# A change to a kernel

A Trainium2 kernel in raw Bass. Each change is traced through the code before it is run; then its result is given, and at the end why.

## The inputs

The reference program's inputs, by name, type and shape:

~~~text
x: float32 [2, 1024, 256]
ctx_1024: float32 [2, 64, 256]
mask_BxS2_bf1: bool [2, 64]
mask_SxS2_bk1: bool [1024, 64]
mask_BxSxS2_ik1: int32 [2, 1024, 64]
g_xattn: float32 [4]
g_ffn: float32 [4]
L0_xattn_Wq: float32 [256, 256]
L0_xattn_bq: float32 [256]
L0_xattn_Wk: float32 [256, 256]
L0_xattn_bk: float32 [256]
L0_xattn_Wv: float32 [256, 256]
L0_xattn_bv: float32 [256]
L0_xattn_Wo: float32 [256, 256]
L0_xattn_bo: float32 [256]
L0_xattn_gamma: float32 [256]
L0_xattn_beta: float32 [256]
L0_ffn_Wr: float32 [256, 8]
L0_ffn_br: float32 [8]
L0_ffn_W1: float32 [8, 256, 1024]
L0_ffn_b1: float32 [8, 1024]
L0_ffn_W2: float32 [8, 1024, 256]
L0_ffn_b2: float32 [8, 256]
L1_xattn_Wq: float32 [256, 256]
L1_xattn_bq: float32 [256]
L1_xattn_Wk: float32 [256, 256]
L1_xattn_bk: float32 [256]
L1_xattn_Wv: float32 [256, 256]
L1_xattn_bv: float32 [256]
L1_xattn_Wo: float32 [256, 256]
L1_xattn_bo: float32 [256]
L1_ffn_Wg: float32 [8, 256, 1024]
L1_ffn_Wu: float32 [8, 256, 1024]
L1_ffn_Wd: float32 [8, 1024, 256]
L2_xattn_Wq: float32 [256, 256]
L2_xattn_Wk: float32 [256, 256]
L2_xattn_Wv: float32 [256, 256]
L2_xattn_wq_h: float32 [256, 16]
L2_xattn_bq_h: float32 [16]
L2_xattn_wk_h: float32 [256, 16]
L2_xattn_bk_h: float32 [16]
L2_xattn_wv_h: float32 [256, 16]
L2_xattn_bv_h: float32 [16]
L2_xattn_Wo: float32 [256, 256]
L2_ffn_router_w: float32 [8, 256]
L2_ffn_w1: float32 [8, 256, 1024]
L2_ffn_b1: float32 [8, 1024]
L2_ffn_w2: float32 [8, 1024, 256]
L2_ffn_b2: float32 [8, 256]
L3_xattn_wq_kernel: float32 [256, 256]
L3_xattn_wq_bias: float32 [256]
L3_xattn_wk_kernel: float32 [256, 256]
L3_xattn_wk_bias: float32 [256]
L3_xattn_wv_kernel: float32 [256, 256]
L3_xattn_wv_bias: float32 [256]
L3_xattn_wo_kernel: float32 [256, 256]
L3_xattn_wo_bias: float32 [256]
L3_ffn_gate_w: float32 [256, 8]
L3_ffn_gate_b: float32 [8]
L3_ffn_w1: float32 [8, 256, 1024]
L3_ffn_b1: float32 [8, 1024]
L3_ffn_w2: float32 [8, 1024, 256]
L3_ffn_b2: float32 [8, 256]
~~~

## The kernel

This version passes the check below. Parts that the changes do not touch are left out, as marked.

~~~python
from contextlib import ExitStack
import numpy as np
import concourse.bass as bass
from concourse import mybir
ALU = mybir.AluOpType
ACT = mybir.ActivationFunctionType
AX = mybir.AxisListType
F32 = mybir.dt.float32
F32R = mybir.dt.float32r
BF16 = mybir.dt.bfloat16
U8 = mybir.dt.uint8
I32 = mybir.dt.int32
U32 = mybir.dt.uint32
P = 128
B, SEQ, D = 2, 1024, 256
S2 = 64
T = B * SEQ
NT = T // P
TB = NT // B
KD = D // P
GROUP = 4
GT = GROUP * P
NG = NT // GROUP
# ... lines 24 to 27 left out
E = 8
F = 1024
FC = F // P
# ... lines 31 to 39 stand in the diff
IR = {0: 256, 2: 384, 3: 384}
TOPK = {0: 1, 2: 1, 3: 2}
# ... lines 42 to 45 left out
PIECE = 1024
def build(nc, a, out, subs):
    with ExitStack() as ctx:
        def sb(name, shape, dt=F32, stack=ctx):
            return stack.enter_context(nc.sbuf_tensor(name, shape, dt))
        def sem(name):
            return ctx.enter_context(nc.semaphore(name))
        xs = sb("xs", [P, NT, D])
        lnx = sb("lnx", [P, NT, D])
        xT = sb("xT", [P, KD, T])
        ident = sb("ident", [P, P])
# ... lines 57 to 61 left out
        zero = sb("zero", [P, 1])
        primer = sb("primer", [P, 8])
        gates = sb("gates", [P, 8])
        gates_raw = sb("gates_raw", [P, 8])
        ctx_sb = sb("ctx_sb", [P, D])
        ctxT = sb("ctxT", [P, KD, P])
        bn = sb("bn", [P, NT, 6])
        st_sum, st_dif, st_m2, st_sq, st_var, st_std, st_rstd, st_mean = (
# ... lines 70 to 77 stand in the diff
        b1c = sb("b1c", [P, 4, E * FC])
        b2c = sb("b2c", [P, 4, E * KD])
        tri = sb("tri", [P, P], BF16)
        ones_b = sb("ones_b", [P, P], BF16)
        mask_b = sb("mask_b", [P, NT, E], BF16)
# ... lines 83 to 102 left out
        y_tok = {l: nc.dram_tensor(f"y_tok{l}", (TOPK[l] * T, D), F32, kind="Internal").ap() for l in TOPK}
# ... lines 104 to 143 left out
        with ExitStack() as a0_mem:
# ... lines 145 to 157 left out
            q_inv = asb("q_inv", [P, 2, KD, GT])
            q_o = asb("q_o", [P, KD, GT])
        xTh = sb("xTh", [P, KD, T], F32R)
        xTl = sb("xTl", [P, KD, T], F32R)
        h_act = sb("h_act", [P, 2, GT])
# ... lines 163 to 168 stand in the diff
        const_done, gates_done = sem("const_done"), sem("gates_done")
        ctx_tr, ctxT_done = sem("ctx_tr"), sem("ctxT_done")
        bn_done, var_done, std_done, ln_done = sem("bn_done"), sem("var_done"), sem("std_done"), sem("ln_done")
        tr_done, xt_done, xl_done = sem("tr_done"), sem("xt_done"), sem("xl_done")
        x_done, link_s, out_done = sem("x_done"), sem("link_s"), sem("out_done")
        a0_kv, a0_kmin, a0_kexp, a0_k, a0_kvcopy = (
            sem(f"a0_{n}") for n in ("kv", "kmin", "kexp", "k", "kvcopy"))
        a0_q, a0_r, a0_add, a0_den, a0_t, a0_num, a0_o, a0_proj, a0_res, a0_beta, a0_xb, a0_gam, std_ln = (
# ... lines 177 to 185 stand in the diff
            sem(f"m_{n}") for n in ("ptr", "pta", "ptd", "av", "rs", "oh", "otr", "ot", "proj", "bo"))
        m_tab = sem("m_tab")
        in_moe, zeroed = sem("in_moe"), sem("zeroed")
        r_logits, r_sub, r_exp, r_mask, r_rank, r_idx = (sem(f"r_{n}") for n in ("logits", "sub", "exp", "mask", "rank", "idx"))
        r_item, r_code, r_hot, r_tok, ln_kept = sem("r_item"), sem("r_code"), sem("r_hot"), sem("r_tok"), sem("ln_kept")
        x_tr, x_hi, x_lo, y_out, y_tr, y_copied = (
            sem(n) for n in ("x_tr", "x_hi", "x_lo", "y_out", "y_tr", "y_copied"))
        m_act, y_half = sem("m_act"), sem("y_half")
        x_in = [sem("x_in0"), sem("x_in1")]
# ... lines 195 to 200 stand in the diff
            return v
        block = ctx.enter_context(nc.Block())
        x_dram = a["x"].rearrange("b (t p) d -> p (b t) d", p=P)
# ... lines 204 to 210 stand in the diff
            if name in COUNTS:
                PIECES[name], _, CHUNKS[name], EXPERTS[name] = at
                at = [x + y for x, y in zip(at, COUNTS[name])]
        LOADS, at = {}, [0, 0, 0, 0]
# ... lines 215 to 221 stand in the diff
            before = [b for b in MOE if b < l]
            MC[f"ffn{l}"] = sum(ITEMS[b] * FC for b in before)
            FETCHED[l] = sum(TOPK[b] for b in before + [l])
            HOT[l] = NG * sum(TOPK[b] for b in before)
            ROW_MOVES[l] = [sum((ITEMS[b] + 1 - s) // 2 * (IR[b] // P) for b in before) for s in range(2)]
        PRIMED = 4
        WAT = {layer: i + 1 for i, layer in enumerate(l for l in (0, 1, 2, 3) if f"attn{l}" in subs)}
        MASKS = {layer: i + 1 for i, layer in enumerate(l for l in (1, 2, 3) if f"attn{l}" in subs)}
        N = {name: i for i, name in enumerate(subs)}
        @block.sync
        def _(sp):
# ... lines 233 to 239 left out
            def load_moe():
# ... lines 241 to 244 left out
                sp.dma_start(rb[:, 0, :], row(a["L0_ffn_br"], E)).then_inc(in_moe, 16)
                sp.dma_start(rb[:, 3, :], row(a["L3_ffn_gate_b"], E)).then_inc(in_moe, 16)
            def zero_outputs():
# ... lines 248 to 255 stand in the diff
                    sp.wait_ge(w_lo, PIECES[f"ffn{layer}"] + 4 * u + q + 1)
                    if q < 2:
                        sp.dma_start(wraw[:, q, :], w1.rearrange("e (k p) f -> e k p f", p=P)[e, q]).then_inc(w_in[q], 16)
                    else:
                        sp.dma_start(wraw[:, q, :].rearrange("p (c d) -> p c d", c=4),
# ... lines 261 to 266 left out
            def moe(layer):
# ... lines 268 to 278 left out
                for g in range(NG):
                    for c in range(TOPK[layer]):
                        dst = lnx if c == 0 else y_second
                        sp.dma_start(dst[:, g * GROUP:(g + 1) * GROUP, :], rows[c][:, g * GROUP:(g + 1) * GROUP, :]).then_inc(fetched[g], 16)
            def load_wat(n):
                if n > 0:
                    before = max(l for l in range(n) if f"attn{l}" in N)
# ... lines 286 to 295 left out
            def load_vectors(layer, n):
                sp.wait_ge(x_done, NT * n)
                for i, v in enumerate(("bv", "bo")):
                    sp.dma_start(brow[:, i, :], row(a[f"L{layer}_{v}"], D)).then_inc(in_bias, 16)
                for i, v in enumerate(("bq", "bk")):
                    sp.dma_start(bcol[:, KD * i:KD * (i + 1)], a[f"L{layer}_{v}"]).then_inc(in_bias, 16)
                if layer == 1:
                    sp.dma_start(mask8[:, 0:B, :], a["mask_BxS2_bf1"].rearrange("(o b) s -> o b s", o=1).to_broadcast([P, B, S2])).then_inc(in_mask, 16)
# ... lines 304 to 319 stand in the diff
                sp.dma_start(bh[:, :], a["attn2_bias"]).then_inc(in_a2, 16)
                sp.dma_start(bvh[:, :], row(a["L2_xattn_bv_h"], HD)).then_inc(in_a2, 16)
                sp.dma_start(mask8[:, :, :], a["mask_SxS2_bk1"].rearrange("(t p) s -> p t s", p=P)).then_inc(in_mask, 16)
            if "ffn0" in N:
# ... lines 324 to 326 left out
            if "ffn0" in N:
# ... lines 328 to 330 left out
                load_vectors(1, N["attn1"])
# ... lines 332 to 337 stand in the diff
            for layer in (2, 3):
                if layer == 3 and "attn3" in N:
                    load_vectors(3, N["attn3"])
                if f"ffn{layer}" in N:
                    sp.wait_ge(w_lo, PRIMED + PIECES[f"ffn{layer}"])
# ... lines 343 to 355 left out
        def _(pool):
# ... lines 357 to 384 left out
            pool.memset(primer[:, 5:6], 0.0).then_inc(y_out, PRIMED)
# ... lines 386 to 394 stand in the diff
            pool.tensor_scalar(brow0[:, 3:5, :], brow0[:, 3:5, :], gates[:, 0:1], None, ALU.mult).then_inc(a0_beta, 1)
# ... lines 396 to 400 left out
            def mha(layer, m, n):
# ... lines 402 to 413 left out
                for i in range(NT):
                    pool.tensor_tensor(xs[:, i, :], xs[:, i, :], brow[:, 2, :], ALU.add).then_inc(m_bo, 1)
                with pool.Fori(0, NT, 2) as i:
                    for j in range(2):
# ... lines 418 to 437 stand in the diff
                def lower(u, q):
                    pool.wait_ge(w_hi, PIECES[name] + 4 * u + q + 1)
                    pool.tensor_tensor(wlo[:, u % 2, q, :], wraw[:, q, :], whi[:, u % 2, q, :].bitcast(F32), ALU.subtract).then_inc(w_lo, 1)
# ... lines 441 to 463 left out
                for e in range(items):
# ... lines 465 to 474 left out
                    if low:
                        lower(e + 1, 3)
                scatter(items - 1)
            if "ffn0" in N:
                moe(0)
# ... lines 480 to 486 stand in the diff
                    pool.tensor_copy(ctxD[:, :, :, r, :], ctxT[:, :, :].rearrange("p k (b s) -> p k b s", b=B)).then_inc(a2_pool, 1)
# ... lines 488 to 495 left out
        def _(pe):
            def mm(out_, lhsT, rhs, start, stop):
                return pe.matmul(out_, lhsT, rhs, start=start, stop=stop)
# ... lines 499 to 517 left out
            def attn0():
# ... lines 519 to 527 left out
                def query(s):
# ... lines 529 to 531 left out
                    blk = slice(s * GT, (s + 1) * GT)
# ... lines 533 to 584 left out
            def mha(layer, m, n):
# ... lines 586 to 656 left out
                step(NT - 1, 1, ahead=False)
# ... lines 658 to 728 stand in the diff
                pe.wait_ge(in_moe, 16 * 11)
                def router(g):
                    pe.wait_ge(xt_done, NG * n + g + 1)
# ... lines 732 to 747 left out
                used = IR[layer] // P * items
# ... lines 749 to 762 left out
                def up(e, s, f, start=False):
                    c = CHUNKS[name] + e * FC + f
                    if f == 0:
                        pe.wait_ge(w_lo, PRIMED + PIECES[name] + 4 * e + 2)
                        pe.wait_ge(x_lo, EXPERTS[name] + e + 1)
                    if not start or f >= 2:
                        pe.wait_ge(f_lo, c - 1)
                    w = slice(f * P, (f + 1) * P)
                    tok = slice(s * GT * 2, s * GT * 2 + cap)
                    o = ps[:, f % 2, 0:cap]
                    for k in range(KD):
                        mm(o, whi[:, s, k, w], xTh[:, k, tok], k == 0, False)
                        mm(o, whi[:, s, k, w], xTl[:, k, tok], False, False)
                        last = mm(o, wlo[:, s, k, w], xTh[:, k, tok], False, k == KD - 1)
                    last.then_inc(f_up, 1)
                def down(e, s, f):
                    c = CHUNKS[name] + e * FC + f
                    if f % 4 == 0:
                        pe.wait_ge(w_lo, PRIMED + PIECES[name] + 4 * e + 3 + f // 4)
                    pe.wait_ge(f_lo, c + 1)
                    if f == 0:
                        pe.wait_ge(y_out, PRIMED + EXPERTS[name] + e - 1)
                    for d in range(KD):
                        w = slice((f % 4) * D + d * P, (f % 4) * D + (d + 1) * P)
                        q = 2 + f // 4
                        o = ps[:, 2 + 2 * s + d, 0:cap]
                        mm(o, whi[:, s, q, w], h_hi[:, f % 4, 0:cap], f == 0, False)
                        mm(o, whi[:, s, q, w], h_lo[:, f % 4, 0:cap], False, False)
                        last = mm(o, wlo[:, s, q, w], h_hi[:, f % 4, 0:cap], False, f == FC - 1)
                    last.then_inc(f_used, 1)
# ... lines 793 to 889 left out
        def _(act):
# ... lines 891 to 897 left out
            def copy_turned(n, dst, wide=False):
                for g in range(NG):
                    act.wait_ge(tr_done, NG * n + g + 1)
                    act.activation(dst[:, :, g * GT:(g + 1) * GT], ps[:, (g if wide else g % 2) * 2:(g if wide else g % 2) * 2 + 2, :],
                                   ACT.Copy).then_inc(xt_done, 1)
# ... lines 903 to 910 left out
                def copy(g):
                    act.wait_ge(tr_done, g + 1)
                    act.activation(xT[:, :, g * GT:(g + 1) * GT], ps[:, 2 + g % 2 * 2:4 + g % 2 * 2, :], ACT.Copy).then_inc(xt_done, 1)
# ... lines 914 to 954 left out
            def mha(layer, m, n):
# ... lines 956 to 991 left out
                step(NT - 2, 0, queries=False)
# ... lines 993 to 1018 stand in the diff
                func = {0: ACT.Relu, 2: ACT.Gelu, 3: ACT.Relu}[layer]
                def weights_upper(u, s, q):
                    act.wait_ge(w_in[q], 16 * (LOADS[name][q] + u + 1))
                    act.activation(whi[:, s, q, :], wraw[:, q, :], ACT.Copy).then_inc(w_hi, 1)
# ... lines 1023 to 1089 left out
        def _(dve):
# ... lines 1091 to 1190 left out
            def mha(layer, m, n):
# ... lines 1192 to 1208 left out
                if layer == 1:
                    nb = B
                    src = mask8[:, 0:B, :]
                else:
                    nb = NT
                    src = mask32[:, :, :]
# ... lines 1215 to 1261 left out
                step(NT - 1, 1, ahead=False)
# ... lines 1263 to 1311 stand in the diff
                next_stats(n, NT - 1)
            def per_token(v, k=E):
                return v.unsqueeze(2).to_broadcast([P, NT, k])
# ... lines 1315 to 1415 left out
                def lower(e, f):
                    dve.wait_ge(f_hi, CHUNKS[name] + e * FC + f + 1)
                    dve.tensor_tensor(h_lo[:, f % 4, 0:cap], ps[:, f % 2, 0:cap], h_hi[:, f % 4, 0:cap].bitcast(F32), ALU.subtract).then_inc(f_lo, 1)
# ... lines 1419 to 1539 left out
    for layer, names in ((1, "L1_xattn_b{}"), (3, "L3_xattn_w{}_bias")):
# ... lines 1541 to 1544 left out
    for layer in (0, 1):
# ... lines 1546 to 1549 left out
    for layer, (router, w, b) in {0: ("L0_ffn_Wr", "W", "b"), 2: ("L2_ffn_router_w", "w", "b"), 3: ("L3_ffn_gate_w", "w", "b")}.items():
# ... lines 1551 to 1563 left out
~~~

## The check

Each version is built for the chip and then run in the instruction-level simulator with its race detector on. The run must end, and the outputs must be finite and agree with the reference within bounds. A version can fail by a data race, a semaphore race, a deadlock, NaN or inf, wrong values, a read of memory that it has not written, or a refusal by the build. The simulator fills memory that was never written with NaN and refuses most reads of bytes that still belong to an earlier tile.

## Change 1, to the kernel above

~~~diff
--- before.py
+++ after.py
@@ -31,9 +31,18 @@
 LN_EPS = 1e-5
 BIG = 3.0e38
 MASKED = {1: -10000.0, 2: -1.0e9, 3: -1.0e9}
-HALF = F // 2
-FH = HALF // P
-UNITS = 2 * E
+FH = 4
+QUARTER = F // 4
+UNITS = 4 * E
+PAIRED = 2 * GT
+UP = {n: i + 1 for i, n in enumerate(("g2", "g5", "u2", "u5", "g1", "u1", "g3", "g6", "u3", "u6", "g7", "u7", "g4", "u4"))}
+COPY = {n: i + 1 for i, n in enumerate(("g2", "g5", "u2", "u5", "g3", "u3"))}
+SUM = {n: i + 1 for i, n in enumerate(("g11", "u11", "g12", "u12", "g22", "u22"))}
+CHUNK = {n: i + 1 for i, n in enumerate(("11", "12", "22", "21"))}
+X_OPS = {n: i for i, n in enumerate(("21", "T1", "11", "22", "T2", "T3", "T4"))}
+W_OPS = {n: i for i, n in enumerate(("11", "12", "22", "S1", "S3", "S2", "S4"))}
+PRODUCTS = {1: ("11", "11"), 2: ("12", "21"), 3: ("S4", "22"), 4: ("22", "T4"), 5: ("S1", "T1"), 6: ("S2", "T2"), 7: ("S3", "T3")}
+UP_COLS, W_COLS = 7 * 2 * P, 7 * 2 * P + 2 * D
 SLOTS = 3 * P
 CAP = {0: 256, 2: 384, 3: 320}
 ITEMS = {0: T // 256 + E - 1, 2: E, 3: E}
@@ -70,8 +79,9 @@
             sb(n, [P, NT]) for n in ("st_sum", "st_dif", "st_m2", "st_sq", "st_var", "st_std", "st_rstd", "st_mean"))
         wat = sb("wat", [P, 4, KD, D])
         wraw = sb("wraw", [P, 4, PIECE])
-        whi = sb("whi", [P, 2, 4, PIECE], F32R)
-        wlo = sb("wlo", [P, 2, 4, PIECE], F32R)
+        wsplit = sb("wsplit", [P, 16 * PIECE], F32R)
+        whi = wsplit[:, 0:8 * PIECE].rearrange("p (s q w) -> p s q w", s=2, q=4)
+        wlo = wsplit[:, 8 * PIECE:16 * PIECE].rearrange("p (s q w) -> p s q w", s=2, q=4)
         ps = ctx.enter_context(nc.psum_tensor("ps", [P, 8, 512], F32))
         wr = sb("wr", [P, 4, KD, E])
         rb = sb("rb", [P, 4, E])
@@ -163,6 +173,19 @@
         h_32 = sb("h_32", [P, 2, GT])
         h_hi = sb("h_hi", [P, FH, GT], F32R)
         h_lo = sb("h_lo", [P, FH, GT], F32R)
+        pair_w = wsplit[:, 0:4 * W_COLS].rearrange("p (s h w) -> p s h w", s=2, h=2)
+        pair_up = [[pair_w[:, z, h, 0:UP_COLS].rearrange("p (o m w) -> p o m w", o=7, m=2) for h in range(2)] for z in range(2)]
+        pair_down = [[pair_w[:, z, h, UP_COLS:W_COLS].rearrange("p (i d) -> p i d", i=2) for h in range(2)] for z in range(2)]
+        pair_x_rest = wsplit[:, 4 * W_COLS:4 * W_COLS + 6 * PAIRED].rearrange("p (h o t) -> p h o t", h=2, o=3)
+        lnx_flat = lnx[:, :, :].rearrange("p t d -> p (t d)")
+        kept23 = lnx_flat[:, 0:PAIRED].rearrange("p (m t) -> p m t", m=2)
+        x_sums = lnx_flat[:, PAIRED:3 * PAIRED].rearrange("p (o t) -> p o t", o=4)
+        kept5 = lnx_flat[:, 3 * PAIRED:4 * PAIRED].rearrange("p (m t) -> p m t", m=2)
+        zero_row = lnx_flat[:, PAIRED:PAIRED + D]
+        raw_flat = wraw[:, :, :].rearrange("p q w -> p (q w)")
+        raw_up = [raw_flat[:, z * 6 * D:z * 6 * D + 4 * D].rearrange("p (m k i w) -> p m k i w", m=2, k=KD, i=2) for z in range(2)]
+        raw_down = [raw_flat[:, z * 6 * D + 4 * D:(z + 1) * 6 * D].rearrange("p (i d) -> p i d", i=2) for z in range(2)]
+        w_sums = raw_flat[:, 12 * D:16 * D].rearrange("p (o m w) -> p o m w", o=4, m=2)
         in_ctx, in_gate = sem("in_ctx"), sem("in_gate")
         in_x = [sem(f"in_x{g}") for g in range(NG)]
         in_wat, in_bias, in_mask = sem("in_wat"), sem("in_bias"), sem("in_mask")
@@ -177,9 +200,13 @@
             sem(f"a0_{n}") for n in
             ("q", "r", "add", "den", "t", "num", "o", "proj", "res", "beta", "xb", "gam", "ln"))
         w_in = [sem(f"w_in{q}") for q in range(4)]
-        w_hi, w_lo, w_used = sem("w_hi"), sem("w_lo"), sem("w_used")
-        f_up, f_act, f_h, f_hi, f_lo, f_used, f_yevac, f_back = (
-            sem(f"f_{n}") for n in ("up", "act", "h", "hi", "lo", "used", "yevac", "back"))
+        w_hi, w_lo = sem("w_hi"), sem("w_lo")
+        f_up, f_hi, f_lo, f_used, f_back = (sem(f"f_{n}") for n in ("up", "hi", "lo", "used", "back"))
+        p_raw = [sem("p_raw0"), sem("p_raw1")]
+        p_wsum, p_whi, p_wup, p_wdown = (sem(f"p_{n}") for n in ("wsum", "whi", "wup", "wdown"))
+        p_xsum, p_xhi, p_xlo = (sem(f"p_{n}") for n in ("xsum", "xhi", "xlo"))
+        p_up, p_copy, p_sum, p_act, p_h, p_hi, p_lo, p_down, p_y = (
+            sem(f"p_{n}") for n in ("up", "copy", "sum", "act", "h", "hi", "lo", "down", "y"))
         m_kv, m_kt, m_kblk, m_q, m_qt, m_s, m_min, m_max, m_sub, m_exp = (
             sem(f"m_{n}") for n in ("kv", "kt", "kblk", "q", "qt", "s", "min", "max", "sub", "exp"))
         m_ptr, m_pta, m_ptd, m_av, m_rs, m_oh, m_otr, m_ot, m_proj, m_bo = (
@@ -195,6 +222,16 @@
         y_st = [sem("y_st0"), sem("y_st1")]
         fetched = [sem(f"fetched{g}") for g in range(NG)]
         a2_pe, a2_act, a2_dve, a2_pool, in_a2 = (sem(f"a2_{n}") for n in ("pe", "act", "dve", "pool", "in"))
+        SLOT = {"11": 0, "12": 1, "21": 2, "22": 3}
+        BACK = (1, 2, 4, 5, 0, 3, 1, 2)
+        def x_block(kj, tp):
+            k, j = int(kj[0]) - 1, int(kj[1]) - 1
+            return xT[:, k, (2 * tp + j) * GT:(2 * tp + j + 1) * GT]
+        def x_operand(half, op, tp):
+            o, cols = X_OPS[op], slice(tp * GT, (tp + 1) * GT)
+            if o < 4:
+                return (xTh, xTl)[half][:, o // 2, o % 2 * PAIRED + tp * GT:o % 2 * PAIRED + (tp + 1) * GT]
+            return pair_x_rest[:, half, o - 4, cols]
         def row(v, n):
             return v.rearrange("(o n) -> o n", o=1).to_broadcast([P, n])
         def col(v):
@@ -204,7 +241,6 @@
         BIAS = {0: 96, 1: 64, 3: 64}
         bias_at = {0: 96, 1: 160, 3: 224}
         COUNTS = {f"ffn{l}": (4 * ITEMS[l], ITEMS[l], ITEMS[l] * FC, ITEMS[l]) for l in ITEMS}
-        COUNTS["ffn1"] = (3 * UNITS, UNITS, UNITS * NG * FH, 0)
         PIECES, CHUNKS, EXPERTS = {}, {}, {}
         at = [0, 0, 0, 0]
         for name in subs:
@@ -215,7 +251,7 @@
         for name in subs:
             if name in COUNTS:
                 LOADS[name] = list(at)
-                at = [x + COUNTS[name][1] * (q < 3 or name != "ffn1") for q, x in enumerate(at)]
+                at = [x + COUNTS[name][1] for x in at]
         MOE = [l for l in (0, 2, 3) if f"ffn{l}" in subs]
         FETCHED, MC, ROW_MOVES, HOT = {}, {}, {}, {}
         for l in MOE:
@@ -248,8 +284,8 @@
                 sp.wait_ge(zeroed, 1)
                 for l in (2, 3):
                     for h in range(TOPK[l]):
-                        sp.dma_start(y_tok[l].rearrange("(h p c) d -> h p (c d)", h=TOPK[l], p=P)[h],
-                                     lnx[:, :, :].rearrange("p t d -> p (t d)")).then_inc(zeroed, 16)
+                        sp.dma_start(y_tok[l].rearrange("(h p c) d -> h p c d", h=TOPK[l], p=P)[h],
+                                     zero_row.unsqueeze(1).to_broadcast([P, T // P, D])).then_inc(zeroed, 16)
             def expert_weights(layer, e, u, pieces=range(4)):
                 w1, w2 = a[f"L{layer}_w1"], a[f"L{layer}_w2"]
                 for q in pieces:
@@ -304,16 +340,22 @@
                 else:
                     sp.dma_start(mask32[:, :, :], a["mask_BxSxS2_ik1"].rearrange("b (t p) s -> p (b t) s", p=P)).then_inc(in_mask, 16)
             def stream_ffn1():
-                with sp.Fori(0, E) as e:
-                    for half in range(2):
-                        for q, src in enumerate((a["L1_ffn_Wg"], a["L1_ffn_Wu"], a["L1_ffn_Wd"])):
-                            sp.wait_ge(w_lo, PIECES["ffn1"] + 6 * e + 3 * half + q + 2)
-                            if q < 2:
-                                sp.dma_start(wraw[:, q, :].rearrange("p (k f) -> p k f", k=KD),
-                                             src.rearrange("e (k p) (h f) -> e h p k f", p=P, h=2)[e, half]).then_inc(w_in[q], 16)
-                            else:
-                                sp.dma_start(wraw[:, q, :].rearrange("p (c d) -> p c d", c=FH),
-                                             src.rearrange("e (h c p) d -> e h p c d", h=2, p=P)[e, half]).then_inc(w_in[q], 16)
+                def load_unit(e, quarter, z):
+                    for m, src in enumerate((a["L1_ffn_Wg"], a["L1_ffn_Wu"])):
+                        sp.dma_start(raw_up[z][:, m, :, :, :].rearrange("p k i w -> p k (i w)"),
+                                     src.rearrange("e (k p) (h f) -> e h p k f", p=P, h=4)[e, quarter]).then_inc(p_raw[z], 16)
+                    sp.dma_start(raw_down[z], a["L1_ffn_Wd"].rearrange("e (h i p) d -> e h p i d", h=4, p=P)[e, quarter]).then_inc(p_raw[z], 16)
+                if "ffn0" in N:
+                    sp.wait_ge(w_lo, PRIMED + PIECES["ffn0"] + COUNTS["ffn0"][0])
+                for u in range(2):
+                    load_unit(0, u, u)
+                for u in range(2, 4):
+                    sp.wait_ge(p_wdown, u - 1)
+                    load_unit(0, u, u % 2)
+                with sp.Fori(1, E) as e:
+                    for quarter in range(4):
+                        sp.wait_ge(p_wdown, 4 * e + quarter - 1)
+                        load_unit(e, quarter, quarter % 2)
             def load_attn2(n):
                 sp.wait_ge(x_done, NT * n)
                 sp.dma_start(wh[:, :, :, :], a["attn2_heads"].rearrange("i (k p) j -> p i k j", p=P)).then_inc(in_a2, 16)
@@ -332,6 +374,7 @@
             if "ffn1" in N:
                 stream_ffn1()
                 zero_outputs()
+                sp.wait_ge(p_wdown, UNITS)
             if "attn2" in N:
                 load_wat(2)
                 load_attn2(N["attn2"])
@@ -386,9 +429,7 @@
             for s in range(2):
                 pool.dma_start(primer[0:1, 3 + s:4 + s], a["g_ffn"].rearrange("(o n) -> o n", o=1)[:, s:s + 1]).then_inc(y_st[s], 16)
             pool.memset(primer[:, 0:1], 0.0).then_inc(w_lo, PRIMED)
-            pool.memset(primer[:, 1:2], 0.0).then_inc(w_used, 2)
             pool.memset(primer[:, 2:3], 0.0).then_inc(f_used, 1)
-            pool.memset(primer[:, 6:7], 0.0).then_inc(f_yevac, 1)
             pool.wait_ge(in_bias, bias_at[0])
             pool.wait_ge(gates_done, 1)
             pool.tensor_scalar(nbcol0[:, :], bcol0[:, :], -1.0, None, ALU.mult).then_inc(a0_beta, 1)
@@ -418,20 +459,47 @@
                         pool.wait_ge(m_max, NT * m + i + j + 1)
                         pool.tensor_tensor(sc[:, j, :, :], sc[:, j, :, :], smax[:, j, :].unsqueeze(2).to_broadcast([P, H, S2]),
                                            ALU.subtract).then_inc(m_sub, 1)
-            def split(layer, ppu):
-                def unit(u, s):
-                    pool.wait_ge(w_used, u + 1)
-                    for q in range(ppu):
-                        done = PIECES[layer] + u * ppu + q + 1
-                        pool.wait_ge(w_in[q], 16 * (LOADS[layer][q] + u + 1))
-                        pool.tensor_tensor(whi[:, s, q, :], wraw[:, q, :], zero[:, :].to_broadcast([P, PIECE]), ALU.add).then_inc(w_hi, 1)
-                        pool.wait_ge(w_hi, done)
-                        pool.tensor_tensor(wlo[:, s, q, :], wraw[:, q, :], whi[:, s, q, :].bitcast(F32), ALU.subtract).then_inc(w_lo, 1)
-                pool.wait_ge(tr_done, NG * (N[layer] + 1))
-                pool.memset(lnx[:, :, :], 0.0).then_inc(zeroed, 1)
-                with pool.Fori(0, COUNTS[layer][1], 2) as u:
-                    for s in range(2):
-                        unit(u + s, s)
+            def ffn1(n):
+                def high(out_, in_, shape):
+                    return pool.tensor_tensor(out_, in_, zero[:, :].to_broadcast(shape), ALU.add)
+                def unit(u, z, start=False):
+                    pool.wait_ge(p_raw[z], 48 if start else 24 * (u - z) + 48)
+                    raw, (hi, lo), (d_hi, d_lo) = raw_up[z], pair_up[z], pair_down[z]
+                    pool.tensor_tensor(w_sums[:, 0, :, :], raw[:, :, 0, 1, :], raw[:, :, 1, 1, :], ALU.add).then_inc(p_wsum, 1)
+                    pool.tensor_tensor(w_sums[:, 1, :, :], raw[:, :, 0, 0, :], raw[:, :, 0, 1, :], ALU.subtract).then_inc(p_wsum, 1)
+                    pool.wait_ge(p_wsum, 4 * u + 1)
+                    pool.tensor_tensor(w_sums[:, 2, :, :], w_sums[:, 0, :, :], raw[:, :, 0, 0, :], ALU.subtract).then_inc(p_wsum, 1)
+                    if not start:
+                        pool.wait_ge(p_up, 28 * (u - 1))
+                    for k in range(KD):
+                        high(hi[:, k, :, :], raw[:, :, k, 0, :], [P, 2, P]).then_inc(p_whi, 1)
+                    high(hi[:, 2, :, :], raw[:, :, 1, 1, :], [P, 2, P]).then_inc(p_whi, 1)
+                    pool.wait_ge(p_wsum, 4 * u + 3)
+                    pool.tensor_tensor(w_sums[:, 3, :, :], raw[:, :, 1, 0, :], w_sums[:, 2, :, :], ALU.subtract).then_inc(p_wsum, 1)
+                    for k in range(KD):
+                        pool.wait_ge(p_whi, 5 * u + k + 1)
+                        pool.tensor_tensor(lo[:, k, :, :], raw[:, :, k, 0, :], hi[:, k, :, :].bitcast(F32), ALU.subtract).then_inc(p_wup, 1)
+                    pool.wait_ge(p_whi, 5 * u + 3)
+                    pool.tensor_tensor(lo[:, 2, :, :], raw[:, :, 1, 1, :], hi[:, 2, :, :].bitcast(F32), ALU.subtract).then_inc(p_wup, 1)
+                    pool.wait_ge(p_wsum, 4 * u + 4)
+                    high(hi[:, 3:7, :, :], w_sums[:, :, :, :], [P, 4, 2, P]).then_inc(p_whi, 1)
+                    pool.wait_ge(p_whi, 5 * u + 4)
+                    pool.tensor_tensor(lo[:, 3:7, :, :], w_sums[:, :, :, :], hi[:, 3:7, :, :].bitcast(F32), ALU.subtract).then_inc(p_wup, 1)
+                    if not start:
+                        pool.wait_ge(p_down, 4 * (u - 1))
+                    high(d_hi, raw_down[z], [P, 2, D]).then_inc(p_whi, 1)
+                    pool.wait_ge(p_whi, 5 * u + 5)
+                    pool.wait_ge(p_wup, 4 * (u + 1))
+                    pool.tensor_tensor(d_lo, raw_down[z], d_hi.bitcast(F32), ALU.subtract).then_inc(p_wdown, 1)
+                    pool.wait_ge(p_wdown, u + 1)
+                unit(0, 0, start=True)
+                pool.wait_ge(tr_done, NG * (n + 1))
+                unit(1, 1, start=True)
+                pool.wait_ge(p_xlo, 14)
+                pool.memset(zero_row, 0.0).then_inc(zeroed, 1)
+                with pool.Fori(2, UNITS, 2) as u:
+                    for z in range(2):
+                        unit(u + z, z)
             def moe(layer):
                 name = f"ffn{layer}"
                 nth, items, tiles, on_pool = MOE.index(layer), ITEMS[layer], IR[layer] // P, not LOW_ON_VECTOR[layer]
@@ -480,7 +548,7 @@
             if "attn1" in N:
                 mha(1, 0, N["attn1"])
             if "ffn1" in N:
-                split("ffn1", 3)
+                ffn1(N["ffn1"])
             if "attn2" in N:
                 pool.wait_ge(x_done, NT * N["attn2"])
                 for r in range(2):
@@ -658,71 +726,117 @@
                 turn_heads(NT - 1)
                 output(NT - 1)
             def ffn1(n):
-                shared = CHUNKS["ffn1"]
                 turn_norm(n, wide=True)
-                pe.wait_ge(xt_done, NG * n + 3)
-                pe.wait_ge(xl_done, 3)
-                def up(c, s, f, blk, start=False, left=False):
-                    if not (start and f < 2):
-                        pe.wait_ge(f_h, c - 1)
-                    tok = bass.ts(blk, GT)
-                    for q in range(2):
-                        for k in range(KD):
-                            w = slice(k * HALF + f * P, k * HALF + (f + 1) * P)
-                            o = ps[:, (f % 2) * 2 + q, :]
-                            first = mm(o, whi[:, s, q, w], xTh[:, k, tok], k == 0, False)
-                            if left and q == k == 0:
-                                first.then_inc(w_used, 1)
-                            mm(o, whi[:, s, q, w], xTl[:, k, tok], False, False)
-                            last = mm(o, wlo[:, s, q, w], xTh[:, k, tok], False, k == KD - 1)
-                    last.then_inc(f_up, 1)
-                def down(c, s, f):
-                    pe.wait_ge(f_lo, shared + c + 1)
-                    if f == 0:
-                        pe.wait_ge(f_yevac, c // FH + 1)
+                GA, GB, GC, UA, UB, UC = range(6)
+                BANK = {1: (GA, UA), 6: (GA, UA), 7: (GA, UA), 4: (GA, UA), 2: (GB, UB), 5: (GC, UC), 3: (GC, UC)}
+                def product(m, i, z, tp, fresh):
+                    w_op, x_op = PRODUCTS[i]
+                    o, w = ps[:, BANK[i][m], :], W_OPS[w_op]
+                    w_hi, w_lo = pair_up[z][0][:, w, m, :], pair_up[z][1][:, w, m, :]
+                    x_hi, x_lo = x_operand(0, x_op, tp), x_operand(1, x_op, tp)
+                    pe.matmul(o, w_hi, x_hi, start=fresh, stop=False, skip_group_check=True)
+                    pe.matmul(o, w_hi, x_lo, start=False, stop=False, skip_group_check=True)
+                    last = pe.matmul(o, w_lo, x_hi, start=False, stop=True, skip_group_check=True)
+                    last.then_inc(p_up, 1)
+                    return last
+                def down(z, j, i):
                     for d in range(KD):
-                        w = slice(f * D + d * P, f * D + (d + 1) * P)
-                        o = ps[:, 4 + d, :]
-                        mm(o, whi[:, s, 2, w], h_hi[:, f, :], f == 0, False)
-                        mm(o, whi[:, s, 2, w], h_lo[:, f, :], False, False)
-                        last = mm(o, wlo[:, s, 2, w], h_hi[:, f, :], False, f == FH - 1)
-                    last.then_inc(f_used, 1)
-                def unit(u, s, start=False):
-                    pe.wait_ge(w_lo, PRIMED + PIECES["ffn1"] + 3 * u + 2)
-                    c0 = u * (NG * FH)
-                    for f in range(FH):
-                        up(c0 + f, s, f, 0, start, left=f == 2 and not start)
-                        if f == 2:
-                            pe.wait_ge(w_lo, PRIMED + PIECES["ffn1"] + 3 * (u + 1))
-                        if f >= 2:
-                            down(c0 + f - 2, s, f - 2)
-                        elif not start:
-                            down(c0 + f - 2, 1 - s, f + 2)
-                    if start:
-                        pe.wait_ge(xt_done, NG * (n + 1))
-                        pe.wait_ge(xl_done, NG)
-                    with pe.Fori(1, NG) as blk:
-                        for f in range(FH):
-                            c = c0 + blk * FH + f
-                            up(c, s, f, blk)
-                            down(c - 2, s, (f + 2) % FH)
-                unit(0, 0, start=True)
-                with pe.Fori(1, UNITS - 1, 2) as u:
-                    unit(u, 1)
-                    unit(u + 1, 0)
-                unit(UNITS - 1, 1)
-                last_c = UNITS * NG * FH
-                down(last_c - 2, 1, FH - 2)
-                down(last_c - 1, 1, FH - 1)
-                pe.wait_ge(f_yevac, UNITS * NG + 1)
-                for i in range(NT):
-                    if i >= 4:
-                        pe.wait_ge(x_done, NT * n + i - 3)
+                        o, w = ps[:, 6 + d, :], slice(d * P, (d + 1) * P)
+                        mm(o, pair_down[z][0][:, i, w], h_hi[:, 2 * i + j, :], i == 0, False)
+                        mm(o, pair_down[z][0][:, i, w], h_lo[:, 2 * i + j, :], False, False)
+                        last = mm(o, pair_down[z][1][:, i, w], h_hi[:, 2 * i + j, :], False, i == 1)
+                    return last
+                def group(u, z, tp, first=False, fresh_x=False):
+                    G = 2 * u + tp
+                    before = 1 - z if tp == 0 else z
+                    pe.wait_ge(p_wup, 4 * (u + 1))
+                    def need_x(op):
+                        if fresh_x:
+                            pe.wait_ge(p_xlo, 7 * tp + X_OPS[op] + 1)
+                    need_x("21")
+                    product(0, 2, z, tp, True)
+                    need_x("T1")
+                    product(0, 5, z, tp, True)
+                    if first:
+                        pe.wait_ge(xt_done, NG * n + 3)
+                    product(1, 2, z, tp, True)
+                    product(1, 5, z, tp, True)
+                    need_x("11")
+                    if not first:
+                        pe.wait_ge(p_act, 4 * G)
+                    product(0, 1, z, tp, True)
+                    if not first:
+                        pe.wait_ge(p_h, 4 * G)
+                    product(1, 1, z, tp, True)
+                    if not first:
+                        if tp == 0:
+                            pe.wait_ge(p_wdown, u)
+                        else:
+                            pe.wait_ge(p_wdown, u + 1)
+                        pe.wait_ge(p_lo, 4 * G)
+                        if fresh_x:
+                            pe.wait_ge(xt_done, NG * (n + 1))
+                        else:
+                            pe.wait_ge(p_y, 2 * (G - 1))
+                        for i in range(2):
+                            last = down(before, 0, i)
+                        last.then_inc(p_down, 1)
+                    need_x("22")
+                    pe.wait_ge(p_copy, 6 * G + COPY["g5"])
+                    product(0, 3, z, tp, False)
+                    need_x("T2")
+                    pe.wait_ge(p_sum, 6 * G + SUM["g11"])
+                    product(0, 6, z, tp, False)
+                    pe.wait_ge(p_copy, 6 * G + COPY["u5"])
+                    product(1, 3, z, tp, False)
+                    pe.wait_ge(p_sum, 6 * G + SUM["u11"])
+                    product(1, 6, z, tp, False)
+                    if not first:
+                        pe.wait_ge(p_y, 2 * G - 1)
+                        down(before, 1, 0)
+                    need_x("T3")
+                    pe.wait_ge(p_sum, 6 * G + SUM["g12"])
+                    product(0, 7, z, tp, False)
+                    pe.wait_ge(p_sum, 6 * G + SUM["u12"])
+                    product(1, 7, z, tp, False)
+                    if not first:
+                        last = down(before, 1, 1)
+                        last.then_inc(p_down, 1)
+                    need_x("T4")
+                    pe.wait_ge(p_sum, 6 * G + SUM["g22"])
+                    product(0, 4, z, tp, False)
+                    pe.wait_ge(p_sum, 6 * G + SUM["u22"])
+                    product(1, 4, z, tp, False)
+                group(0, 0, 0, first=True, fresh_x=True)
+                group(0, 0, 1, fresh_x=True)
+                group(1, 1, 0)
+                group(1, 1, 1)
+                with pe.Fori(2, UNITS, 2) as u:
+                    for z in range(2):
+                        for tp in range(2):
+                            group(u + z, z, tp)
+                G = 2 * UNITS - 1
+                def back(i, bank, at):
                     for d in range(KD):
-                        last = pe.transpose(ps[:, i % 4, d * P:(d + 1) * P], xT[:, d, i * P:(i + 1) * P], ident[:, :])
-                        if i == d == 0:
-                            last.then_inc(w_used, 1)
-                    last.then_inc(f_back, 1)
+                        last = pe.transpose(ps[:, bank, at * D + d * P:at * D + (d + 1) * P], xT[:, d, i * P:(i + 1) * P], ident[:, :])
+                    if at == 1:
+                        last.then_inc(f_back, 1)
+                pe.wait_ge(p_y, 2 * G)
+                for i in range(2 * GROUP):
+                    back(i, BACK[i // 2], i % 2)
+                pe.wait_ge(p_lo, 4 * (G + 1))
+                for j in range(2):
+                    if j == 1:
+                        pe.wait_ge(p_y, 2 * G + 1)
+                    for i in range(2):
+                        last = down(1, j, i)
+                    last.then_inc(p_down, 1)
+                for i in range(2 * GROUP, 3 * GROUP):
+                    back(i, BACK[i // 2], i % 2)
+                pe.wait_ge(p_y, 2 * G + 2)
+                pe.wait_ge(x_done, NT * n + GROUP)
+                for i in range(3 * GROUP, NT):
+                    back(i, BACK[i // 2], i % 2)
             def moe(layer, n):
                 name = f"ffn{layer}"
                 nth, cap, items, tiles = MOE.index(layer), CAP[layer], ITEMS[layer], IR[layer] // P
@@ -993,26 +1107,80 @@
                 step(NT - 1, 1, queries=False, more=False)
                 heads(NT - 1)
             def ffn1(n):
-                shared = CHUNKS["ffn1"]
                 std(n)
-                copy_turned(n, xTh, wide=True)
-                def silu(c, f):
-                    act.wait_ge(f_up, shared + c + 1)
-                    act.activation(h_act[:, f % 2, :], ps[:, (f % 2) * 2, :], ACT.Silu).then_inc(f_act, 1)
-                def upper(c, f):
-                    act.wait_ge(f_h, c + 1)
-                    act.wait_ge(f_used, shared + c - FH + 2)
-                    act.activation(h_hi[:, f, :], h_32[:, f % 2, :], ACT.Copy).then_inc(f_hi, 1)
-                for f in range(FH):
-                    silu(f, f)
-                    if f > 0:
-                        act.wait_ge(f_h, f)
-                        act.activation(h_hi[:, f - 1, :], h_32[:, (f - 1) % 2, :], ACT.Copy).then_inc(f_hi, 1)
-                with act.Fori(1, UNITS * NG) as blk:
-                    for f in range(FH):
-                        silu(blk * FH + f, f)
-                        upper(blk * FH + f - 1, (f - 1) % FH)
-                upper(UNITS * NG * FH - 1, FH - 1)
+                act.preload_act_table(ACT.Silu)
+                def copy(g):
+                    act.wait_ge(tr_done, NG * n + g + 1)
+                    act.activation(xT[:, :, g * GT:(g + 1) * GT], ps[:, 2 * g:2 * g + 2, :], ACT.Copy).then_inc(xt_done, 1)
+                def x_high(op, tp):
+                    if op[0] == "T":
+                        act.wait_ge(p_xsum, 4 * tp + int(op[1]))
+                        src = x_sums[:, int(op[1]) - 1, :]
+                    else:
+                        act.wait_ge(xt_done, NG * n + 2 * tp + int(op[1]))
+                        src = x_block(op, tp)
+                    act.activation(x_operand(0, op, tp), src, ACT.Copy).then_inc(p_xhi, 1)
+                def keep(G, m, i):
+                    name = "gu"[m] + str(i)
+                    act.wait_ge(p_up, 14 * G + UP[name])
+                    if i == 3:
+                        act.wait_ge(p_sum, 6 * G + SUM["gu"[m] + "11"])
+                    dst = (kept5 if i == 5 else kept23)[:, m, :]
+                    act.activation(dst, ps[:, 3 * m + (1 if i == 2 else 2), :], ACT.Copy).then_inc(p_copy, 1)
+                def silu(G, c):
+                    if c == "21":
+                        act.wait_ge(p_up, 14 * G + UP["g4"])
+                        src = ps[:, 0, :]
+                    else:
+                        act.wait_ge(p_sum, 6 * G + SUM["g" + c])
+                        src = h_act[:, c == "12", :]
+                    act.activation(h_act[:, c in ("12", "21"), :], src, ACT.Silu).then_inc(p_act, 1)
+                def high(G, c):
+                    act.wait_ge(p_h, 4 * G + CHUNK[c])
+                    act.activation(h_hi[:, SLOT[c], :], h_32[:, c in ("12", "21"), :], ACT.Copy).then_inc(p_hi, 1)
+                def group(G, first=False, x_next=False):
+                    if not first:
+                        act.wait_ge(p_sum, 6 * G)
+                    keep(G, 0, 2)
+                    keep(G, 0, 5)
+                    keep(G, 1, 2)
+                    keep(G, 1, 5)
+                    silu(G, "11")
+                    if x_next:
+                        for op in ("21", "T1", "11", "22"):
+                            x_high(op, 1)
+                    if not first:
+                        act.wait_ge(p_down, 2 * G - 1)
+                    high(G, "11")
+                    keep(G, 0, 3)
+                    keep(G, 1, 3)
+                    silu(G, "12")
+                    if x_next:
+                        for op in ("T2", "T3", "T4"):
+                            x_high(op, 1)
+                    silu(G, "22")
+                    if not first:
+                        act.wait_ge(p_down, 2 * G)
+                    high(G, "12")
+                    high(G, "22")
+                    silu(G, "21")
+                    high(G, "21")
+                copy(0)
+                copy(1)
+                x_high("21", 0)
+                x_high("T1", 0)
+                copy(2)
+                x_high("11", 0)
+                x_high("22", 0)
+                copy(3)
+                for op in ("T2", "T3", "T4"):
+                    x_high(op, 0)
+                group(0, first=True, x_next=True)
+                for G in range(1, 4):
+                    group(G)
+                with act.Fori(4, 2 * UNITS, 2) as G:
+                    for tp in range(2):
+                        group(G + tp)
             def moe(layer, n):
                 name = f"ffn{layer}"
                 nth, cap, items, tiles = MOE.index(layer), CAP[layer], ITEMS[layer], IR[layer] // P
@@ -1263,49 +1431,105 @@
                 residual(NT - 1)
                 next_stats(n, NT - 1)
             def ffn1(n):
-                shared = CHUNKS["ffn1"]
                 norm(n)
-                for g in range(NG):
-                    dve.wait_ge(xt_done, NG * n + g + 1)
-                    tok = slice(g * GT, (g + 1) * GT)
-                    dve.tensor_tensor(xTl[:, :, tok], ps[:, 2 * g:2 * g + 2, :], xTh[:, :, tok].bitcast(F32),
-                                      ALU.subtract).then_inc(xl_done, 1)
-                def product(c, f, start=False):
-                    dve.wait_ge(f_act, c + 1)
-                    if not start:
-                        dve.wait_ge(f_hi, shared + c - 1)
-                        dve.wait_ge(f_lo, shared + c - 1)
-                    dve.tensor_tensor(h_32[:, f % 2, :], h_act[:, f % 2, :], ps[:, (f % 2) * 2 + 1, :], ALU.mult).then_inc(f_h, 1)
-                def lower(c, f):
-                    dve.wait_ge(f_hi, shared + c + 1)
-                    dve.tensor_tensor(h_lo[:, f, :], h_32[:, f % 2, :], h_hi[:, f, :].bitcast(F32), ALU.subtract).then_inc(f_lo, 1)
-                def add_up(blk, first=False):
-                    dve.wait_ge(f_used, shared + blk * FH + FH + 1)
-                    dve.wait_ge(f_yevac, blk + 1)
-                    tok = bass.ts(blk % NG, GT)
-                    if first:
-                        dve.tensor_copy(xT[:, :, tok], ps[:, 4:6, :]).then_inc(f_yevac, 1)
-                        return
-                    dve.tensor_tensor(xT[:, :, tok], xT[:, :, tok], ps[:, 4:6, :], ALU.add).then_inc(f_yevac, 1)
-                for f in range(FH):
-                    product(f, f, start=f < 2)
-                    if f > 0:
-                        lower(f - 1, f - 1)
-                def block_steps(blk, first=False):
-                    for f in range(FH):
-                        product(blk * FH + f, f)
-                        lower(blk * FH + f - 1, (f - 1) % FH)
-                        if f == 1:
-                            add_up(blk - 1, first)
-                for blk in range(1, NG + 1):
-                    block_steps(blk, first=True)
-                with dve.Fori(NG + 1, UNITS * NG) as blk:
-                    block_steps(blk)
-                lower(UNITS * NG * FH - 1, FH - 1)
-                add_up(UNITS * NG - 1)
+                def x_sum(i, tp):
+                    lhs, rhs = {1: (x_block("12", tp), x_block("11", tp)), 2: (x_block("22", tp), x_sums[:, 0, :]),
+                                3: (x_block("22", tp), x_block("12", tp)), 4: (x_block("21", tp), x_sums[:, 1, :])}[i]
+                    if i in (2, 4):
+                        dve.wait_ge(p_xsum, 4 * tp + i - 1)
+                    dve.tensor_tensor(x_sums[:, i - 1, :], lhs, rhs, ALU.subtract).then_inc(p_xsum, 1)
+                def x_low(op, tp):
+                    dve.wait_ge(p_xhi, 7 * tp + X_OPS[op] + 1)
+                    src = x_sums[:, int(op[1]) - 1, :] if op[0] == "T" else x_block(op, tp)
+                    dve.tensor_tensor(x_operand(1, op, tp), src, x_operand(0, op, tp).bitcast(F32), ALU.subtract).then_inc(p_xlo, 1)
+                def add(G, c, m):
+                    name = "gu"[m] + c
+                    last = {"11": "1", "12": "6", "22": "7"}[c]
+                    dve.wait_ge(p_up, 14 * G + UP["gu"[m] + last])
+                    if c != "22":
+                        dve.wait_ge(p_copy, 6 * G + COPY["gu"[m] + {"11": "2", "12": "3"}[c]])
+                    kept = (kept5 if c == "22" else kept23)[:, m, :]
+                    dst = (h_act, h_32)[m][:, c == "12", :]
+                    dve.tensor_tensor(dst, ps[:, 3 * m, :], kept, ALU.add).then_inc(p_sum, 1)
+                def product(G, c):
+                    dve.wait_ge(p_act, 4 * G + CHUNK[c])
+                    z = c in ("12", "21")
+                    if c == "21":
+                        dve.wait_ge(p_up, 14 * G + UP["u4"])
+                        u = ps[:, 3, :]
+                    else:
+                        dve.wait_ge(p_sum, 6 * G + SUM["u" + c])
+                        u = h_32[:, z, :]
+                    dve.tensor_tensor(h_32[:, z, :], h_act[:, z, :], u, ALU.mult).then_inc(p_h, 1)
+                def lower(G, c):
+                    dve.wait_ge(p_hi, 4 * G + CHUNK[c])
+                    dve.tensor_tensor(h_lo[:, SLOT[c], :], h_32[:, c in ("12", "21"), :], h_hi[:, SLOT[c], :].bitcast(F32),
+                                      ALU.subtract).then_inc(p_lo, 1)
+                def add_up(G, tp, j, fresh=False):
+                    dve.wait_ge(p_down, 2 * G + j + 1)
+                    blk = slice((2 * tp + j) * GT, (2 * tp + j + 1) * GT)
+                    if fresh:
+                        dve.tensor_copy(xT[:, :, blk], ps[:, 6:8, :]).then_inc(p_y, 1)
+                    else:
+                        dve.tensor_tensor(xT[:, :, blk], xT[:, :, blk], ps[:, 6:8, :], ALU.add).then_inc(p_y, 1)
+                def group(G, tp, first=False, fresh=False, x_next=False):
+                    if not first:
+                        dve.wait_ge(p_lo, 4 * G)
+                    add(G, "11", 0)
+                    add(G, "11", 1)
+                    product(G, "11")
+                    if x_next:
+                        dve.wait_ge(xt_done, NG * (n + 1))
+                        for i in range(4):
+                            x_sum(i + 1, 1)
+                    if not first:
+                        add_up(G - 1, 1 - tp, 0, fresh)
+                    if x_next:
+                        for op in ("21", "T1", "11", "22"):
+                            x_low(op, 1)
+                    lower(G, "11")
+                    add(G, "12", 0)
+                    add(G, "12", 1)
+                    product(G, "12")
+                    dve.wait_ge(p_lo, 4 * G + 1)
+                    add(G, "22", 0)
+                    add(G, "22", 1)
+                    product(G, "22")
+                    if x_next:
+                        for op in ("T2", "T3", "T4"):
+                            x_low(op, 1)
+                    if not first:
+                        add_up(G - 1, 1 - tp, 1, fresh)
+                    lower(G, "12")
+                    lower(G, "22")
+                    dve.wait_ge(p_lo, 4 * G + 2)
+                    product(G, "21")
+                    lower(G, "21")
+                dve.wait_ge(xt_done, NG * n + 2)
+                x_sum(1, 0)
+                x_low("21", 0)
+                x_sum(2, 0)
+                x_low("T1", 0)
+                x_low("11", 0)
+                dve.wait_ge(xt_done, NG * n + 3)
+                x_sum(3, 0)
+                x_low("22", 0)
+                x_sum(4, 0)
+                for op in ("T2", "T3", "T4"):
+                    x_low(op, 0)
+                dve.wait_ge(p_xlo, 7)
+                group(0, 0, first=True, x_next=True)
+                group(1, 1, fresh=True)
+                group(2, 0, fresh=True)
+                group(3, 1)
+                with dve.Fori(4, 2 * UNITS, 2) as G:
+                    for tp in range(2):
+                        group(G + tp, tp)
                 for i in range(NT):
-                    dve.wait_ge(f_back, i + 1)
-                    dve.scalar_tensor_tensor(out=xs[:, i, :], in0=ps[:, i % 4, 0:D], scalar=gates[:, 5:6], in1=xs[:, i, :],
+                    if i in (3, 6):
+                        add_up(2 * UNITS - 1, 1, i // 6)
+                    dve.wait_ge(f_back, i // 2 + 1)
+                    dve.scalar_tensor_tensor(out=xs[:, i, :], in0=ps[:, BACK[i // 2], i % 2 * D:(i % 2 + 1) * D], scalar=gates[:, 5:6], in1=xs[:, i, :],
                                              op0=ALU.mult, op1=ALU.add).then_inc(x_done, 1)
                     if i > 0:
                         next_stats(n, i - 1)
~~~

### Trace

1. Hunks in order.
- Constants: `FH` stays 4; `UNITS = 32`; `PAIRED = 1024`; `UP`, `COPY`, `SUM`, `CHUNK`, `X_OPS`, `W_OPS`, `PRODUCTS` describe a seven-product Strassen-Winograd scheme.
- Buffers: `whi`/`wlo` become halves of `wsplit`; views over `wsplit`, `lnx`, `wraw`.
- Semaphores: `w_used`, `f_act`, `f_h`, `f_yevac` go; the `p_*` set comes.
- `COUNTS["ffn1"]` goes; `zero_outputs` reads `zero_row`.
- SP: `stream_ffn1` rewritten, plus `wait_ge(p_wdown, UNITS)`.
- Pool: `split` becomes `ffn1`. PE, Act, DVE: `ffn1` rewritten, banks 0-5 for products, 6-7 for down.

2. Sizes. `W_COLS` = 1792+512 = 2304; 4·2304 = 9216; `pair_x_rest` adds 6·1024 = 6144, ending at 15360 of 16384 columns. `lnx_flat` has 16·256 = 4096; `kept5` ends at 4096. `raw_flat` has 4096: z=1 ends at 3072, `w_sums` 3072..4096 = 4·2·128. `pair_x_rest` splits as h=2, o=3, t=1024, and `x_operand` uses o-4 in 0..2 with 512·tp. Each fits.

3. Algebra. W sums: S1=W21+W22 (index k,i), w_sums[1]=W11-W12, w_sums[2]=S1-W11, w_sums[3]=W21-S2. In raw, index is [m,k,i]: slot 0 = raw[k0,i1]+raw[k1,i1]; with W^T, block (i,k) = raw[k,i], this is A21+A22 = S1. Slot 1 = raw[0,0]-raw[0,1] = A11-A21 = S3. Slot 2 = S1-A11 = S2. Slot 3 = raw[1,0]-S2 = A12-S2 = S4. `W_OPS` puts S1, S3, S2, S4 at 3..6: it matches. hi 0,1 are raw[k,0] = A11, A12; hi 2 is A22.
X: T1=B12-B11, T2=B22-T1, T3=B22-B12, T4=B21-T2 in the code's sign. Standard Winograd: C11=P1+P2; U2=P1+P6; U3=U2+P7; C12=U2+P5+S4·B22; C21=U3-A22·(T2-B21)=U3+A22·T4; C22=U3+P5. P6=S2T2, P7=S3T3, P5=S1T1, P3=S4B22. All match.

4. Chunks: "11" = GA(P1)+kept2; "12" = GA(P1+P6)+kept of bank GC, holding P5+P3; "22" = GA(U3)+kept5; "21" = GA + P4. Bank GC accumulates 3 with `fresh` False after 5. Flag bits: bank GC starts fresh by product 5 each group, so accumulating onto it is right. `kept23` for i=3 is overwritten after `SUM 11`, which `keep` waits for. Bank for copy i=3: `3*m+2` = GC. Good.

5. UP order against PE issue order: g2,g5,u2,u5,g1,u1,g3,g6,u3,u6,g7,u7,g4,u4. Identical. COPY order: g2,g5,u2,u5,g3,u3: `group` on Act does the same. SUM: 11,11,12,12,22,22 with g first. CHUNK 11,12,22,21: silu issued 11,12,22,21; product same; high same; lower 11,12,22,21. All match.

6. PE bank hazards at the next group. Product(0,2) writes bank 1 (GB) of G: who still reads? `keep g2` of G-1, long before. The PE waits `p_copy` and `p_sum` in G-1, up to SUM u22 = 6, which on DVE follows everything for bank GB. Bank 2 (GC): copy g3 precedes SUM g12, awaited. Bank 0 read by silu "21": `p_act, 4*G` before product(0,1). Bank 3 read by product 21: `p_h 4*G`. Product 6 on GA waits SUM g11, after copying; product 7 waits SUM g12; product 4 waits g22. Product 3 on GC waits COPY g5. All closed.

7. First group. Banks 0..7 hold turned x from `turn_norm(wide=True)`, and Act copies group g from banks 2g,2g+1. GB=1 is freed by xt_done 1. Product(0,2) needs `p_xlo 1`: x_low 21 follows DVE `xt_done NG*n+2`. So banks 0-3 are copied; GC = 2 good. UB=4 and UC=5 guarded by `xt_done NG*n+3`. Bank 6,7 down first in G=1: `fresh_x` gives `xt_done NG*(n+1)`. Closed.

8. `down` pacing. G: down(before,0) waits `p_lo 4G`, `p_y 2(G-1)` for G≥2: add_up of (G-2) chunk j=1, done. Before down j=1: `p_y 2G-1`, i.e. add_up(G-1,j=0). DVE: add_up j=0 of G-1 within group G comes after product 11; waits p_down 2(G-1)+1. PE's first down of G gives count 2(G-1)+1. Consistent. Row-of-blocks: h_hi index `2*i+j`: SLOT 11=0, 12=1, 21=2, 22=3; i selects the F half, j the token half. d weights `raw_down` [i]. Consistent.

9. Deadlock across engines in group G. Down j=0 needs p_lo 4G (DVE end of G-1) with no dependence on G. DVE `add 11` needs g1 and copy g2; product(0,1) needs p_act 4G, fine. Act `high 11` waits p_down 2G-1: PE down j=0, which precedes any wait on group G copies. DVE add_up j=0 then lower 11. DVE add 12 needs P6, copy g3: Act high 11 → keep. PE between: SUM g11, u11, then `p_y 2G-1` (add_up j=0, before lower). Fine. Down j=1 second half issues after SUM u12; Act waits `p_down 2G` before high 12, after silu 22, which needs SUM g22 after g7, ahead of it in PE. DVE add_up j=1 waits p_down 2G, before lower 12. PE g4 waits SUM g22, ahead. No cycle.

10. In x_next, Act with G=0 does x_high 21,T1,11,22 for tp=1, needing `p_xsum 4+1`, given by DVE after product 11 (needs silu 11, issued earlier) . DVE then x_low, before lower 11; Act high 11 follows. T2.. in Act needs p_xsum 6..8, done. DVE x_low T2 after product 22, which needs silu 22, issued after x_high. Closed. p_xhi order at tp=0: Act 21,T1,11,22,T2,T3,T4; X_OPS same; DVE x_low same. x_sum(3,0) reads block 22, which is g=1, so present.

11. `x_sums` overwritten for tp=1 while tp=0 sums may be read: Act's T reads end before group 0 (DVE x_low waits p_xhi 7), DVE's own guarded by `p_xlo 7`. `x_sum(2)` waits p_xsum for its input. x_sum(1..4) write separate slots. `kept23`/`kept5` in lnx overwritten by Act in group 0: lnx is read by PE turn_norm; g2 depends on p_up, which PE issues after all transposes, completing in order. `x_sums` at lnx 1024..3072, token tiles 4..11, groups 1-2: DVE x_sum(1,0) writes `lnx` 1024..1536, tile 4,5 when only `xt_done NG*n+2` is reached; transposes of group 1 (tiles 4-7) are complete there, tr_done 2. x_sum(2,0) writes 1536..2048, tiles 6,7, group 1. x_sum(3) writes 2048..2560, tiles 8,9 after xt_done+3. x_sum(4) 2560..3072, tiles 10,11. Exactly fits.

12. xT as turned x and as accumulator. add_up(0,j=0,fresh) writes blk 0 of xT in group 1 on DVE; readers of blk 0: x_high "11" tp 0 on Act, awaited through p_xhi 7. tp=1 blocks are read by Act x_high in group 0 and overwritten by group 2's add_up; DVE waited p_xhi 14. Group(1): add_up(0, tp=0), fresh; group(2): add_up(1,tp=1), fresh; group(3): add_up(2) accumulate. Right.

13. Pool. `p_raw[z]` gets 48 per unit; unit u waits 24(u-z)+48: u=2,z=0 (call passes u+z): u=2 → 96; u=3,z=1 → 96. Good. Reload of raw z waits `p_wdown u-1`; d_lo waits p_wup 4(u+1) and whi order, so raw reads finish: w_sums slot reads completed too through p_wsum. `w_sums` overwrite in unit u+1: readers completed under p_wup. Pool up overwrite waits `p_up 28(u-1)`, all products of unit u-2. d_hi waits `p_down 4(u-1)`: groups up to 2u-3, both j, i.e. unit u-2. PE down for unit u-2's last group occurs in group 2u-2, reachable since unit u-1 is loaded. Fine. whi waits: counts per unit 5 (2,1,1,1), p_wup 2+1+1=4.

14. Unit 0 on Pool: old `whi`/`wlo` use by ffn0's PE must end. Pool's unit(0,0,start=True) writes `hi` with no wait on PE; the removed `w_used`/tr_done stood there. SP's `w_lo` wait shows only splits finished, not PE reads of whi. The last `scatter(items - 1)` precedes it on Pool, but its waits are in lines left out; the later `pool.wait_ge(tr_done, ...)` covers only unit 1. Undecided on the printed lines, though a scatter needs the last output rows, which come after the PE's last `down`.

15. Does anything refill `wraw` early? With `COUNTS["ffn1"]` gone, ffn2's `w_lo` wait is met at once; `sp.wait_ge(p_wdown, UNITS)` blocks it until Pool's last raw read.

16. Zeros: `memset(zero_row)` overwrites `x_sums` slot 0 after `p_xlo 14`; its readers are finished by then, and `kept23`/`kept5` do not overlap it. DMA count stays three.

17. h buffers. Add 22 rewrites slot 0 of `h_act`/`h_32` after `p_lo 4G+1`; product 21 rewrites `h_32` slot 1 after `p_lo 4G+2`; silu 21 follows Act's wait on product 12 in `high 12`. `h_hi` slots 0,2 wait `p_down 2G-1`, slots 1,3 `p_down 2G`. Closed.

18. Tail, G=63. `p_y 126` completes tp 0; tiles 0-7 go to banks 1,2,4,5, drained by SUM u22. Final downs fill 6,7; DVE evacuates at i=3 and i=6, needing only f_back 1..3, already issued. Tiles 8-11 use banks 0,3 after `p_lo 256`; tiles 12-15 reuse banks 1,2 after four `x_done`. No cycle.

19. Operand form: `zero[:, :].to_broadcast([P, 2, P])` raises rank from 2 to 3 or 4, where other uses call `unsqueeze` first. Whether the builder accepts it is not shown; no printed rule refuses it.

20. Weighing: algebra, counts, banks and aliases all close. The riskiest access is DVE's write of `x_sums` into `lnx` while turning continues, closed by `dve.wait_ge(xt_done, NG * n + 2)` and `dve.wait_ge(xt_done, NG * n + 3)`. Residual risk lies in the rank-raising broadcast and Pool's early unit 0. The forecast is a pass.

Verdict before the run: it passes the check (chance of passing: 77 in 100).

### Result

The version passed the check. It also gave the right result on a Trainium2 chip.

## Why change 1 passed

A near version failed with a data race:

~~~text
PsumBankConflict: PSUM bank conflict (core 0): DVE READ(ps) and the earlier PE WRITE(ps) both use PSUM bank 1, partitions 0-31, and nothing orders them: the earlier instruction is PE instruction #6490 and engine DVE is only synchronized with PE instructions through #6488.
Prior Instruction I-3498 :  PE Matmult out=[dt.float32@ps_set+896:[[4096, 128], [1, 128]]] in=[dt.float32@ident_set:[[128, 128], [1, 128]], dt.float32@xT_set+2176:[[4096, 128], [1, 128]]] start_tensor_calc=True stop_tensor_calc=True is_transpose=True tile_size=(128, 128) tile_position=(0, 0)  update:S[f_back]++1
[cut]
~~~

From that version to this one:

~~~diff
--- before.py
+++ after.py
@@ -820,5 +820,6 @@
                     for d in range(KD):
                         last = pe.transpose(ps[:, bank, at * D + d * P:at * D + (d + 1) * P], xT[:, d, i * P:(i + 1) * P], ident[:, :])
-                    last.then_inc(f_back, 1)
+                    if at == 1:
+                        last.then_inc(f_back, 1)
                 pe.wait_ge(p_y, 2 * G)
                 for i in range(2 * GROUP):
@@ -1528,5 +1529,5 @@
                     if i in (3, 6):
                         add_up(2 * UNITS - 1, 1, i // 6)
-                    dve.wait_ge(f_back, i + 1)
+                    dve.wait_ge(f_back, i // 2 + 1)
                     dve.scalar_tensor_tensor(out=xs[:, i, :], in0=ps[:, BACK[i // 2], i % 2 * D:(i % 2 + 1) * D], scalar=gates[:, 5:6], in1=xs[:, i, :],
                                              op0=ALU.mult, op1=ALU.add).then_inc(x_done, 1)
~~~

The easiest place to break is the tail of `ffn1`, where two token tiles now share one PSUM bank: `back` writes at `at * D + d * P`, and DVE reads `ps[:, BACK[i // 2], i % 2 * D:(i % 2 + 1) * D]`. Tile 0 and tile 1 both lie in bank 1. In the near version, `f_back` rose after each tile and DVE waited for `i + 1`, so DVE could read tile 0 while PE still transposed tile 1 into the same bank. The message shows this pair. `ps_set+896` is 512 + 384, which is bank 1, `at` = 1, `d` = 1; `xT_set+2176` is 2048 + 128, which is `d` = 1, tile 1. DVE is ordered only through #6488, which fits tile 0's last transpose, and #6490 is tile 1's last.

The passing lines are `if at == 1:` before the increment and `dve.wait_ge(f_back, i // 2 + 1)`: the first read of a bank waits until both tiles are in it. The columns are disjoint, yet the Trainium skill's page on PSUM says two engines collide by bank and quadrant, not by address. When banks 1 and 2 are reused for tiles 12 to 15, `pe.wait_ge(x_done, NT * n + GROUP)` waits for the reads of tiles 0 to 3.

The trace in hindsight. The outcome was right, but the riskiest place was missed. Step 18 came nearest: it follows the tail's banks and finds no cycle, but never asks whether DVE reads one half of a bank while PE writes the other. Step 20 names the `x_sums` write into `lnx` instead.

Step 3, "S1=W21+W22 (index k,i)", is false: the code adds `raw[:, :, 0, 1, :]` and `raw[:, :, 1, 1, :]`, which is W12+W22; the same step then uses the right blocks. Step 12 gives only x_high "11" as blk 0's reader on Act; "21" also reads blk 0, and `p_xhi` 7 covers both.

Step 14 rested on left-out lines, step 19 on unknown builder behaviour. The pass shows that the builder accepts the broadcast and that the simulator found no race in unit 0.

To carry over. When a change packs two tiles into one PSUM bank, check that the reader's semaphore counts whole banks, so that no read starts while the other engine still writes that bank's other half.
